# A change to a kernel

A Trainium2 kernel in raw Bass. Each change is traced through the code before it is run; then its result is given, and at the end why.

## The inputs

The reference program's inputs, by name, type and shape:

~~~text
dense_ctx: float32 [512, 16]
ids: int32 [512, 39]
tbl_0: float32 [1000, 16]
tbl_1: float32 [12500, 16]
tbl_2: float32 [1000, 16]
tbl_3: float32 [12500, 16]
tbl_4: float32 [12500, 16]
tbl_5: float32 [12500, 16]
tbl_6: float32 [125000, 16]
tbl_7: float32 [1250, 16]
tbl_8: float32 [125000, 16]
tbl_9: float32 [12500, 16]
tbl_10: float32 [1250, 16]
tbl_11: float32 [12500, 16]
tbl_12: float32 [125000, 16]
tbl_13: float32 [12500, 16]
tbl_14: float32 [1000, 16]
tbl_15: float32 [125000, 16]
tbl_16: float32 [125000, 16]
tbl_17: float32 [1000, 16]
tbl_18: float32 [1250, 16]
tbl_19: float32 [1250, 16]
tbl_20: float32 [125000, 16]
tbl_21: float32 [1000, 16]
tbl_22: float32 [125000, 16]
tbl_23: float32 [12500, 16]
tbl_24: float32 [125000, 16]
tbl_25: float32 [12500, 16]
tbl_26: float32 [1250, 16]
tbl_27: float32 [12500, 16]
tbl_28: float32 [12500, 16]
tbl_29: float32 [1000, 16]
tbl_30: float32 [1000, 16]
tbl_31: float32 [12500, 16]
tbl_32: float32 [125000, 16]
tbl_33: float32 [1000, 16]
tbl_34: float32 [1000, 16]
tbl_35: float32 [12500, 16]
tbl_36: float32 [1250, 16]
tbl_37: float32 [12500, 16]
tbl_38: float32 [125000, 16]
W_top1: float32 [272, 512]
b_top1: float32 [512]
W_top2: float32 [512, 256]
b_top2: float32 [256]
W_top3: float32 [256, 1]
L0_rec_W0: float32 [1521, 128]
L0_rec_W1: float32 [4992, 128]
~~~

## The kernel

This version passes the check below.

~~~python
from contextlib import ExitStack
import concourse.bass as bass
from concourse import mybir
F32 = mybir.dt.float32
F32R = mybir.dt.float32r
BF16 = mybir.dt.bfloat16
I32 = mybir.dt.int32
ALU = mybir.AluOpType
ACT = mybir.ActivationFunctionType
P = 128
B, NF, D, O = 512, 39, 16, 128
CTX, H1, H2 = 16, 512, 256
TILE = 128
TILES = B // TILE
PAIRS = NF * (NF + 1) // 2
KT = -(-PAIRS // P)
REM = PAIRS - (KT - 1) * P
LEAP = 32
R = 3 * NF
COLS = 512
GROUPS = TILE * D // COLS
GB = COLS // D
BB = P // D
SUB = GB // BB
MX = NF + 1
SELS = KT + 1
GS = TILES * GROUPS
M1, M2 = H1 // P, H2 // P
STEP = KT
BACK = STEP - 1
ROWS0 = 2 * NF
TURNED = R + BACK
WIN = BACK + NF + 2 * STEP
EARLY = 32
CHUNKS = 4
NR = 9
NL = 2
NE = 2
CH = GS * CHUNKS
SMALL = 1000
LOOK_S = 8
LOOK_P = SMALL // LOOK_S
def tiles_of(i):
    return (0,) if i == 0 else (2 * i - 1, 2 * i)
def right_index(c):
    return c // CHUNKS * (CHUNKS - 1) + max(c % CHUNKS - 1, 0)
def right_chunk(rc):
    return rc // (CHUNKS - 1) * CHUNKS + 1 + rc % (CHUNKS - 1)
def turns_first(q):
    return q % GROUPS == GROUPS - 1 and q < GS - 1
L2_SHARE = 6
def layer2_part(c):
    t, i = c // (GROUPS * CHUNKS) - 1, c % (GROUPS * CHUNKS) - (CHUNKS + 1)
    if t < 0 or t == TILES - 1 or i < 0:
        return None
    m0 = i * L2_SHARE
    return (t, m0, min(m0 + L2_SHARE, NF)) if m0 < NF else None
def mlp_tile(q):
    return q // GROUPS - 1 if q % GROUPS == GROUPS - 1 and q >= GROUPS else None
def turn_entries():
    tile = [[("tile", t, b) for b in range(4)] for t in range(TILES)]
    e = [[("e", q, 0)] for q in range(GS)]
    z = [[("z", q, j) for j in range(SUB)] for q in range(GS)]
    out = tile[0]
    for q in range(GS):
        out = out + (tile[q // GROUPS + 1] if turns_first(q) else []) + (z[q - 1] if q else []) + e[q]
    return out + z[GS - 1]
def field(m):
    return (m - BACK) % NF
def cin_tower(nc, A, out):
    ctx = ExitStack()
    with ctx:
        def sb(name, shape, dt=F32):
            return ctx.enter_context(nc.sbuf_tensor(name, shape, dt))
        def sem(name):
            return ctx.enter_context(nc.semaphore(name))
        def windows(ap, offset, *dims):
            return bass.AP(ap.tensor, ap.offset + offset, [ap.ap[0]] + [list(d) for d in dims])
        look = [f for f in range(NF) if A[f"tbl_{f}"].shape[0] == SMALL]
        NL1 = len(look)
        look_banks = [look[n:n + 4] for n in range(0, NL1, 4)]
        def gathered(t, f0, f1):
            return sum(1 for f in range(f0, f1) if t or f not in look)
        ident = sb("ident", [P, P])
        sel = sb("sel", [NF, SELS, P], BF16)
        pick = sb("pick", [NF, WIN], BF16)
        own = sb("own", [P, BB])
        onehot = sb("onehot", [P, SELS, WIN], BF16)
        wr = sb("wr", [R, KT, O])
        w1 = sb("w1", [P, NF, O])
        wt1 = sb("wt1", [P, 2, H1])
        wt1_ctx = sb("wt1_ctx", [CTX, H1])
        wt2 = sb("wt2", [P, M1, H2])
        wt3 = sb("wt3", [P, M2])
        b1 = sb("b1", [P, M1])
        b2 = sb("b2", [P, M2])
        ctx_t = sb("ctx_t", [CTX, B])
        ids = sb("ids", [P, TILES, NF], I32)
        emb = sb("emb", [P, NE, NF * D])
        ext = sb("ext", [P, D, P])
        turned = [sb(f"turned{p}", [TURNED, GROUPS, COLS]) for p in range(2)]
        left = [sb(f"left{p}", [R, COLS]) for p in range(NL)]
        prod0 = [sb(f"prod0{p}", [ROWS0, COLS]) for p in range(2)]
        right_all = sb("right", [P, NR * 2, COLS])
        right = [right_all[:, 2 * p:2 * p + 2, :] for p in range(NR)]
        x1_sb = [sb(f"x1_sb{p}", [P, SUB, O]) for p in range(2)]
        diag = [sb(f"diag{p}", [P, SUB, BB, MX]) for p in range(2)]
        z_all = sb("z_sb", [P, 2, MX, TILE])
        z_sb = [z_all[:, p] for p in range(2)]
        look_tbl = sb("look_tbl", [LOOK_P, NL1, LOOK_S, D])
        look_first = sb("look_first", [LOOK_P, 1], I32)
        look_first_f = sb("look_first_f", [LOOK_P, 1])
        ids_f = sb("ids_f", [P, NF])
        look_ids = sb("look_ids", [LOOK_P, NL1, TILE])
        r2_sb = sb("r2_sb", [P, TILE])
        h1_sb = sb("h1_sb", [P, M1, TILE])
        h2_sb = sb("h2_sb", [P, M2, TILE])
        y_sb = sb("y_sb", [1, B])
        from_ctx = sb("from_ctx", [P, M1, B])
        h1_sum = sb("h1_sum", [P, M1, TILE])
        warm = sb("warm", [1, 1])
        spare = right_all[:, :, :].rearrange("p a b -> p (a b)")
        w0 = spare[:, 0:KT * O]
        w0_mirror = spare[:, KT * O:2 * KT * O]
        look_hot = z_all[:, :, :, :].rearrange("p a m b -> p (a m b)")[0:LOOK_P, 0:LOOK_S * NL1 * TILE].rearrange(
            "p (s n b) -> p s n b", s=LOOK_S, b=TILE)
        w0_parts = sb("w0_parts", [P, KT, 2, O], F32R)
        place_all = sb("place", [P, 3, STEP * R], F32R)
        place = [place_all[:, p, :] for p in range(3)]
        bank = [ctx.enter_context(nc.psum_tensor(f"bank{n}", [P, 512], F32)) for n in range(8)]
        ps_x = bank[0:2]
        ps_turn = bank[2:5]
        ps_mlp = bank[5]
        ps_left = bank[6:8]
        ps_place = [bank[n][0:R, :].rearrange("r (k h o) -> r k h o", k=2, o=O) for n in range(4)]
        ps_look_ids = bank[4:7]
        ps_look = bank[4]
        ps_onehot = bank[7]
        ps_last1 = [bank[n][:, 0:TILE] for n in (6, 7, 0, 1)]
        ps_last2 = bank[2:2 + M2]
        ps_last_y = bank[4]
        turn_order = turn_entries()
        def turn_bank(*entry):
            return ps_turn[turn_order.index(entry) % 3]
        def x_bank(q):
            return ps_x[q % 2]
        s_ids = sem("s_ids")
        s_look_tbl = sem("s_look_tbl")
        s_look_first = sem("s_look_first")
        s_ids_f = sem("s_ids_f")
        s_look_ids = sem("s_look_ids")
        s_look_ids_sb = sem("s_look_ids_sb")
        s_look_hot = sem("s_look_hot")
        s_look = sem("s_look")
        s_look_emb = sem("s_look_emb")
        s_sel = sem("s_sel")
        s_ident = sem("s_ident")
        s_w0 = sem("s_w0")
        s_w1 = sem("s_w1")
        s_ctx_in = sem("s_ctx_in")
        s_wt = sem("s_wt")
        s_ps_onehot = sem("s_ps_onehot")
        s_onehot = sem("s_onehot")
        s_w0_sum = sem("s_w0_sum")
        s_w0_hi = sem("s_w0_hi")
        s_w0_lo = sem("s_w0_lo")
        s_twice = sem("s_twice")
        s_place = sem("s_place")
        s_placed = sem("s_placed")
        s_wr_a = sem("s_wr_a")
        s_wr_d = sem("s_wr_d")
        s_own = sem("s_own")
        s_ones = sem("s_ones")
        s_gather_early = [sem(f"s_gather_early{t}") for t in range(TILES)]
        s_gather = [sem(f"s_gather{t}") for t in range(TILES)]
        s_ext = sem("s_ext")
        s_ext_rest = sem("s_ext_rest")
        s_turn = sem("s_turn")
        s_turned_a = sem("s_turned_a")
        s_turned_d = sem("s_turned_d")
        s_left_in = [sem(f"s_left_in{p}") for p in range(NL)]
        s_right_in = [sem(f"s_right_in{p}") for p in range(NR)]
        s_left_ps = sem("s_left_ps")
        s_prod = sem("s_prod")
        s_l1 = sem("s_l1")
        s_x1 = sem("s_x1")
        s_m = sem("s_m")
        s_diag = sem("s_diag")
        s_z = sem("s_z")
        s_z_sb = sem("s_z_sb")
        s_r2 = sem("s_r2")
        s_r2_sb = sem("s_r2_sb")
        s_ctx = sem("s_ctx")
        s_from_ctx = sem("s_from_ctx")
        s_h1_sum = sem("s_h1_sum")
        s_h1 = sem("s_h1")
        s_h1_sb = sem("s_h1_sb")
        s_h2 = sem("s_h2")
        s_h2_sb = sem("s_h2_sb")
        s_y = sem("s_y")
        s_y_sb = sem("s_y_sb")
        s_out = sem("s_out")
        block = ctx.enter_context(nc.Block())
        @block.sync
        def _(sp):
            sp.dma_start(ids[:, :, :], A["ids"].rearrange("(t p) f -> p t f", p=P)).then_inc(s_ids, 16)
            sp.dma_start(ident[:, :], A["ident"]).then_inc(s_ident, 16)
            sp.dma_start(sel[:, :, :], A["sel"][0:NF, :, :].bitcast(BF16)).then_inc(s_sel, 16)
            for j0, j1, f0 in ((0, BACK, NF - BACK), (BACK, BACK + NF, 0), (BACK + NF, WIN, 0)):
                sp.dma_start(pick[:, j0:j1], A["sel_m"][0:NF, f0:f0 + j1 - j0].bitcast(BF16)).then_inc(s_sel, 16)
            sp.dma_start(w0, A["w0"].rearrange("p k o -> p (k o)")).then_inc(s_w0, 16)
            sp.dma_start(w0_mirror, A["w0_mirror"].rearrange("p k o -> p (k o)")).then_inc(s_w0, 16)
            for n, f in enumerate(look):
                sp.dma_start(look_tbl[:, n, :, :], A[f"tbl_{f}"].rearrange("(p s) d -> p s d", s=LOOK_S)).then_inc(s_look_tbl, 16)
            sp.dma_start(wt1_ctx[:, :], A["wt1_ctx"]).then_inc(s_ctx_in, 16)
            sp.dma_start(ctx_t[:, :], A["ctx_t"]).then_inc(s_ctx_in, 16)
            sp.dma_start(b1[:, :], A["b1"]).then_inc(s_ctx_in, 16)
            sp.dma_start(w1[:, :, :], A["w1"]).then_inc(s_w1, 16)
            sp.dma_start(wt1[:, :, :], A["wt1"]).then_inc(s_wt, 16)
            sp.dma_start(wt2[:, :, :], A["wt2"]).then_inc(s_wt, 16)
            sp.dma_start(wt3[:, :], A["wt3"]).then_inc(s_wt, 16)
            sp.dma_start(b2[:, :], A["b2"]).then_inc(s_wt, 16)
            def load_left(q):
                t, g = divmod(q, GROUPS)
                if q >= NL:
                    sp.wait_ge(s_left_ps, q - NL + 1)
                for i in range(3):
                    sp.dma_start(left[q % NL][i * NF:(i + 1) * NF, :],
                                 turned[t % 2][BACK + STEP * i:BACK + STEP * i + NF, g, :],
                                 ).then_inc(s_left_in[q % NL], 16)
            def load_right(c):
                q, i = divmod(c, CHUNKS)
                t, g = divmod(q, GROUPS)
                rc = right_index(c)
                if rc >= NR:
                    sp.wait_ge(s_l1, right_chunk(rc - NR) + 1)
                for n, k in enumerate(tiles_of(i)):
                    sp.dma_start(right[rc % NR][0:R, n, :], turned[t % 2][k:k + R, g, :]).then_inc(s_right_in[rc % NR], 16)
            for q in range(GS):
                if q % GROUPS == 0:
                    sp.wait_ge(s_turned_a, 2 * (q // GROUPS + 1))
                    sp.wait_ge(s_turned_d, 2 * (q // GROUPS + 1))
                load_left(q)
                for i in range(1, CHUNKS):
                    load_right(q * CHUNKS + i)
            sp.wait_ge(s_y_sb, TILES)
            sp.dma_start(out.rearrange("b o -> o b"), y_sb[:, :]).then_inc(s_out, 16)
            sp.wait_ge(s_out, 16)
        @block.gpsimd
        def _(pool):
            nc.gpsimd.iota(look_first[:, :], pattern=[[0, 1]], base=0, channel_multiplier=LOOK_S).then_inc(s_look_first, 1)
            pool.wait_ge(s_ids, 16)
            for t in range(TILES):
                if t >= NE:
                    pool.wait_ge(s_ext, 3 * (t - NE + 1))
                for f in range(NF):
                    if gathered(t, f, f + 1) == 0:
                        continue
                    nc.gpsimd.indirect_dma_start(
                        out=emb[:, t % NE, f * D:(f + 1) * D], out_offset=None, in_=A[f"tbl_{f}"],
                        in_offset=bass.IndirectOffsetOnAxis(ap=ids[:, t, f:f + 1], axis=0),
                    ).then_inc(s_gather_early[t] if f < EARLY else s_gather[t], 16)
        def take_turned(copy, t, b):
            return copy(turned[t % 2][:, :, :].rearrange("r g (j d b) -> r d (g j) b", d=D, b=BB)[:, b * 4:(b + 1) * 4, :, :],
                        turn_bank("tile", t, b)[0:TURNED, :].rearrange("r (d n b) -> r d n b", d=4, b=BB))
        @block.scalar
        def _(act):
            def extend(t):
                if t:
                    act.wait_ge(s_turn, 4 * t)
                fields = emb[:, t % NE, :].rearrange("p (f d) -> p d f", d=D)
                thrice = ext[:, :, BACK:TURNED].rearrange("p d (i f) -> p i d f", i=3)
                for f0, f1, there in ((0, EARLY, s_gather_early[t]), (EARLY, NF, s_gather[t])):
                    act.wait_ge(there, 16 * gathered(t, f0, f1))
                    nc.scalar.copy(thrice[:, :, :, f0:f1], fields[:, :, f0:f1].unsqueeze(1).to_broadcast([P, 3, D, f1 - f0]),
                                   ).then_inc(s_ext, 1)
                nc.scalar.copy(ext[:, :, 0:BACK], fields[:, :, NF - BACK:NF]).then_inc(s_ext, 1)
            def take_turned_a(t):
                for b in (0, 2):
                    act.wait_ge(s_turn, 4 * t + b + 1)
                    take_turned(nc.scalar.copy, t, b).then_inc(s_turned_a, 1)
            def take_left(q):
                act.wait_ge(s_left_in[q % NL], 48 * (q // NL + 1))
                if q >= 2:
                    act.wait_ge(s_prod, (q - 1) * CHUNKS)
                nc.scalar.copy(ps_left[q % 2][0:R, :], left[q % NL][0:R, :]).then_inc(s_left_ps, 1)
            def take_x1(q):
                act.wait_ge(s_l1, (q + 1) * CHUNKS)
                nc.scalar.copy(x1_sb[q % 2][:, :, :],
                               x_bank(q)[:, :].rearrange("p (j o) -> p j o", j=SUB)).then_inc(s_x1, 1)
            def take_z(q, j):
                act.wait_ge(s_z, q * SUB + j + 1)
                t, g = divmod(q, GROUPS)
                b0 = g * GB + j * BB
                nc.scalar.copy(z_sb[t % 2][:, :, b0:b0 + BB].rearrange("n m b -> n b m"),
                               turn_bank("z", q, j)[:, 0:BB * MX].rearrange("n (b m) -> n b m", m=MX)).then_inc(s_z_sb, 1)
            def take_r2(t):
                act.wait_ge(s_r2, t + 1)
                nc.scalar.copy(r2_sb[:, :], ps_mlp[:, 0:TILE]).then_inc(s_r2_sb, 1)
            def take_h1(t):
                act.wait_ge(s_h1_sum, t + 1)
                nc.scalar.activation(h1_sb[:, :, :], h1_sum[:, :, :], ACT.Relu).then_inc(s_h1_sb, 1)
            def take_h2(t):
                act.wait_ge(s_h2, t + 1)
                for m in range(M2):
                    last = nc.scalar.activation(h2_sb[:, m, :], ps_mlp[:, m * TILE:(m + 1) * TILE], ACT.Relu,
                                                bias=b2[:, m:m + 1])
                last.then_inc(s_h2_sb, 1)
            def take_y(t):
                act.wait_ge(s_y, t + 1)
                nc.scalar.copy(y_sb[:, t * TILE:(t + 1) * TILE], ps_mlp[0:1, 0:TILE]).then_inc(s_y_sb, 1)
            act.wait_ge(s_ids, 16)
            nc.scalar.copy(warm[:, :], ids[0:1, 0, 0:1])
            for n, fields in enumerate(look_banks):
                act.wait_ge(s_look_ids, NL1)
                nc.scalar.copy(look_ids[:, 4 * n:4 * n + len(fields), :],
                               ps_look_ids[n][0:LOOK_P, 0:len(fields) * TILE].rearrange("p (n b) -> p n b", b=TILE),
                               ).then_inc(s_look_ids_sb, 1)
            act.wait_ge(s_w0_sum, 1)
            nc.scalar.copy(w0_parts[:, :, 0, :], w0.rearrange("p (k o) -> p k o", o=O)).then_inc(s_w0_hi, 1)
            act.wait_ge(s_ctx_in, 16 * 3)
            for m in range(M1):
                act.wait_ge(s_ctx, m + 1)
                nc.scalar.activation(from_ctx[:, m, :], bank[m][:, :], ACT.Identity,
                                     bias=b1[:, m:m + 1]).then_inc(s_from_ctx, 1)
            act.wait_ge(s_look, 1)
            for n, f in enumerate(look):
                nc.scalar.copy(emb[:, 0, f * D:(f + 1) * D], ps_look[:, n * D:(n + 1) * D]).then_inc(s_look_emb, 1)
            act.wait_ge(s_look_emb, NL1)
            act.wait_ge(s_placed, 2 * KT)
            for n, ps in enumerate(ps_place):
                k0, k1 = 2 * n, min(2 * n + 2, KT)
                nc.scalar.copy(wr[:, k0:k1, :], ps[:, 0:k1 - k0, 0, :]).then_inc(s_wr_a, 1)
            extend(0)
            take_turned_a(0)
            take_left(0)
            act.wait_ge(s_wt, 16 * 4)
            for q in range(GS):
                for i in range(CHUNKS):
                    c = q * CHUNKS + i
                    if q > 0:
                        if i == 0:
                            take_x1(q - 1)
                    if i == 0 and turns_first(q):
                        extend(q // GROUPS + 1)
                        take_turned_a(q // GROUPS + 1)
                    if i == 1 and q < GS - 1:
                        take_left(q + 1)
                    if q > 0 and 1 <= i < 3:
                        take_z(q - 1, 2 * i - 2)
                        take_z(q - 1, 2 * i - 1)
                    before = layer2_part(c - 1) if c else None
                    if before and before[2] == NF:
                        take_r2(before[0])
                    t = mlp_tile(q)
                    if t is not None and i == 2:
                        take_h1(t)
                    if t is not None and i == 3:
                        take_h2(t)
                    if q and mlp_tile(q - 1) is not None and i == 0:
                        take_y(mlp_tile(q - 1))
            take_x1(GS - 1)
            take_y(TILES - 2)
            for j in range(SUB):
                take_z(GS - 1, j)
            take_r2(TILES - 1)
            for m in range(M1):
                act.wait_ge(s_h1, TILES - 1 + m + 1)
                nc.scalar.activation(h1_sb[:, m, :], ps_last1[m], ACT.Relu, bias=b1[:, m:m + 1]).then_inc(s_h1_sb, 1)
            for m in range(M2):
                act.wait_ge(s_h2, TILES - 1 + m + 1)
                nc.scalar.activation(h2_sb[:, m, :], ps_last2[m][:, 0:TILE], ACT.Relu,
                                     bias=b2[:, m:m + 1]).then_inc(s_h2_sb, 1)
            act.wait_ge(s_y, TILES)
            nc.scalar.copy(y_sb[:, B - TILE:B], ps_last_y[0:1, 0:TILE]).then_inc(s_y_sb, 1)
        @block.vector
        def _(dve):
            def take_turned_d(t):
                for b in (1, 3):
                    dve.wait_ge(s_turn, 4 * t + b + 1)
                    take_turned(nc.vector.tensor_copy, t, b).then_inc(s_turned_d, 1)
            def multiply(c):
                if c >= CH:
                    return
                q, i = divmod(c, CHUNKS)
                t, g = divmod(q, GROUPS)
                if i == 0:
                    dve.wait_ge(s_left_ps, q + 1)
                    if q >= 2:
                        dve.wait_ge(s_l1, (q - 2) * CHUNKS + 1)
                    nc.vector.tensor_tensor(prod0[q % 2][:, :], turned[t % 2][0:ROWS0, g, :], ps_left[q % 2][0:ROWS0, :],
                                            ALU.mult).then_inc(s_prod, 1)
                    return
                rc = right_index(c)
                dve.wait_ge(s_right_in[rc % NR], 32 * (rc // NR + 1))
                nc.vector.tensor_tensor(right[rc % NR][0:R], right[rc % NR][0:R],
                                        ps_left[q % 2][0:R, :].unsqueeze(1).to_broadcast([R, 2, COLS]),
                                        ALU.mult).then_inc(s_prod, 1)
            def spread(q, j):
                if j == 0:
                    dve.wait_ge(s_m, q + 1)
                if q >= 2:
                    dve.wait_ge(s_z, (q - 2) * SUB + j + 1)
                e_m = turn_bank("e", q, 0)[:, j * NF:(j + 1) * NF].unsqueeze(1)
                nc.vector.tensor_tensor(diag[q % 2][:, j, :, 0:NF], e_m.to_broadcast([P, BB, NF]),
                                        own[:, :].unsqueeze(2).to_broadcast([P, BB, NF]),
                                        ALU.mult).then_inc(s_diag, 1)
            def add_ctx(t):
                dve.wait_ge(s_h1, t + 1)
                nc.vector.tensor_tensor(h1_sum[:, :, :], ps_mlp[:, :].rearrange("p (m b) -> p m b", m=M1),
                                        from_ctx[:, :, t * TILE:(t + 1) * TILE], ALU.add).then_inc(s_h1_sum, 1)
            def meet(k2):
                r = P if k2 < KT - 1 else REM
                for n, (a, b) in enumerate(((0, k2 + 1), (k2 + 1, 0))):
                    e = 2 * k2 + n
                    if e >= 3:
                        dve.wait_ge(s_placed, e - 2)
                    to = place[e % 3][0:r, :]
                    last = nc.vector.tensor_tensor(to.rearrange("p (k i m) -> p k i m", k=STEP, i=3),
                                                   windows(onehot[0:r, a, :], BACK, (0, STEP), (STEP, 3), (1, NF)),
                                                   windows(ps_onehot[0:r, b * WIN:(b + 1) * WIN], 0,
                                                           (1, STEP), (0, 3), (1, NF)), ALU.mult)
                    if n:
                        last.then_inc(s_twice, 1)
                        dve.wait_ge(s_twice, k2 + 1)
                        last = nc.vector.tensor_tensor(to[:, BACK * R:BACK * R + NF], to[:, BACK * R:BACK * R + NF].bitcast(F32),
                                                       to[:, BACK * R:BACK * R + NF].bitcast(F32), ALU.subtract)
                    last.then_inc(s_place, 1)
            dve.wait_ge(s_ids, 16)
            nc.vector.tensor_copy(ids_f[:, :], ids[:, 0, :]).then_inc(s_ids_f, 1)
            dve.wait_ge(s_look_first, 1)
            nc.vector.tensor_copy(look_first_f[:, :], look_first[:, :]).then_inc(s_ids_f, 1)
            nc.vector.memset(ext[:, :, TURNED:P], 0.0).then_inc(s_ext_rest, 1)
            dve.wait_ge(s_ident, 16)
            nc.vector.tensor_reduce(own[:, :], ident[:, :].rearrange("p (d c) -> p c d", c=BB), mybir.AxisListType.X,
                                    ALU.add).then_inc(s_own, 1)
            dve.wait_ge(s_own, 1)
            for p in range(2):
                nc.vector.tensor_copy(diag[p][:, :, :, NF:MX],
                                      own[:, :].unsqueeze(1).unsqueeze(3).to_broadcast([P, SUB, BB, 1]),
                                      ).then_inc(s_ones, 1)
            dve.wait_ge(s_ps_onehot, 1)
            nc.vector.tensor_copy(onehot[:, :, :], ps_onehot[:, 0:SELS * WIN].rearrange("p (k f) -> p k f", f=WIN),
                                  ).then_inc(s_onehot, 1)
            dve.wait_ge(s_look_ids_sb, len(look_banks))
            dve.wait_ge(s_ids_f, 2)
            for n in range(LOOK_S):
                nc.vector.tensor_scalar(look_hot[:, n, :, :], look_ids[:, :, :], float(n), look_first_f[:, :],
                                        ALU.subtract, ALU.is_equal).then_inc(s_look_hot, 1)
            dve.wait_ge(s_w0, 16 * 2)
            nc.vector.tensor_tensor(w0, w0, w0_mirror, ALU.add).then_inc(s_w0_sum, 1)
            dve.wait_ge(s_onehot, 1)
            meet(0)
            dve.wait_ge(s_w0_hi, 1)
            dve.wait_ge(s_w0_sum, 1)
            nc.vector.tensor_tensor(w0_parts[:, :, 1, :], w0.rearrange("p (k o) -> p k o", o=O),
                                    w0_parts[:, :, 0, :].bitcast(F32), ALU.subtract).then_inc(s_w0_lo, 1)
            for k2 in range(1, KT):
                meet(k2)
            dve.wait_ge(s_placed, 2 * KT)
            for n, ps in enumerate(ps_place):
                k0, k1 = 2 * n, min(2 * n + 2, KT)
                dve.wait_ge(s_wr_a, n + 1)
                nc.vector.tensor_tensor(wr[:, k0:k1, :], wr[:, k0:k1, :], ps[:, 0:k1 - k0, 1, :], ALU.add).then_inc(s_wr_d, 1)
            take_turned_d(0)
            dve.wait_ge(s_from_ctx, M1)
            for c in range(3):
                multiply(c)
            for q in range(GS):
                for i in range(CHUNKS):
                    c = q * CHUNKS + i
                    if q > 0 and i == 0:
                        for j in range(SUB):
                            spread(q - 1, j)
                    if i == 0 and turns_first(q):
                        take_turned_d(q // GROUPS + 1)
                    if i == 2 and mlp_tile(q) is not None:
                        add_ctx(mlp_tile(q))
                    multiply(c + 3)
            for j in range(SUB):
                spread(GS - 1, j)
        @block.tensor
        def _(pe):
            def take_turn(*entry):
                e = turn_order.index(entry)
                if e >= 3:
                    kind, n, j = turn_order[e - 3]
                    if kind == "tile":
                        pe.wait_ge(s_turned_d if j % 2 else s_turned_a, 2 * n + j // 2 + 1)
                    elif kind == "e":
                        pe.wait_ge(s_diag, (n + 1) * SUB)
                    else:
                        pe.wait_ge(s_z_sb, n * SUB + j + 1)
                return turn_bank(*entry)
            def turn_tile(t):
                for b in range(4):
                    ps = take_turn("tile", t, b)
                    if b == 0:
                        pe.wait_ge(s_ext, 3 * (t + 1))
                    for d in range(4):
                        last = nc.tensor.transpose(ps[:, d * TILE:(d + 1) * TILE], ext[:, b * 4 + d, :], ident[:, :])
                    last.then_inc(s_turn, 1)
            def layer1(c):
                q, i = divmod(c, CHUNKS)
                x = x_bank(q)
                r = R if i else ROWS0
                if i == 0 and q >= 2:
                    pe.wait_ge(s_x1, q - 1)
                pe.wait_ge(s_prod, c + 1)
                for n, k in enumerate(tiles_of(i)):
                    prod = right[right_index(c) % NR][0:r, n, :] if i else prod0[q % 2][:, :]
                    for j in range(SUB):
                        last = nc.tensor.matmul(x[:, j * O:(j + 1) * O], prod[:, j * P:(j + 1) * P], wr[0:r, k, :],
                                                start=(k == 0 and j == 0), stop=(k == KT - 1 and j == SUB - 1))
                last.then_inc(s_l1, 1)
            def turn_e(q):
                t, g = divmod(q, GROUPS)
                ps = take_turn("e", q, 0)
                for j in range(SUB):
                    last = nc.tensor.transpose(ps[:, j * NF:(j + 1) * NF], turned[t % 2][0:NF, g, j * P:(j + 1) * P],
                                               ident[0:NF, 0:NF])
                last.then_inc(s_m, 1)
            def interact(q, j):
                if j == 0:
                    pe.wait_ge(s_x1, q + 1)
                pe.wait_ge(s_diag, q * SUB + j + 1)
                nc.tensor.matmul(take_turn("z", q, j)[:, 0:BB * MX], x1_sb[q % 2][:, j, :],
                                 diag[q % 2][:, j, :, :].rearrange("p b m -> p (b m)"),
                                 start=True, stop=True).then_inc(s_z, 1)
            def layer2(t, m0, m1):
                if m0 == 0:
                    pe.wait_ge(s_z_sb, (t + 1) * (GROUPS * SUB))
                    if t:
                        pe.wait_ge(s_y_sb, t)
                for m in range(m0, m1):
                    last = nc.tensor.matmul(ps_mlp[:, 0:TILE], w1[:, field(m), :], z_sb[t % 2][:, m, :],
                                            start=(m == 0), stop=(m == NF - 1))
                if m1 == NF:
                    last.then_inc(s_r2, 1)
            def hidden1(t):
                pe.wait_ge(s_r2_sb, t + 1)
                for m in range(M1):
                    o, w = ps_mlp[:, m * TILE:(m + 1) * TILE], slice(m * P, (m + 1) * P)
                    nc.tensor.matmul(o, wt1[:, 0, w], z_sb[t % 2][:, NF, :], start=True, stop=False)
                    last = nc.tensor.matmul(o, wt1[:, 1, w], r2_sb[:, :], start=False, stop=True)
                last.then_inc(s_h1, 1)
            def hidden2(t):
                pe.wait_ge(s_h1_sb, t + 1)
                for m in range(M2):
                    for c in range(M1):
                        last = nc.tensor.matmul(ps_mlp[:, m * TILE:(m + 1) * TILE], wt2[:, c, m * P:(m + 1) * P],
                                                h1_sb[:, c, :], start=(c == 0), stop=(c == M1 - 1))
                last.then_inc(s_h2, 1)
            def output(t):
                pe.wait_ge(s_h2_sb, t + 1)
                for c in range(M2):
                    last = nc.tensor.matmul(ps_mlp[0:1, 0:TILE], wt3[:, c:c + 1], h2_sb[:, c, :],
                                            start=(c == 0), stop=(c == M2 - 1))
                last.then_inc(s_y, 1)
            pe.wait_ge(s_ident, 16)
            pe.wait_ge(s_ids_f, 2)
            for n, f in enumerate(look):
                nc.tensor.matmul(ps_look_ids[n // 4][0:LOOK_P, n % 4 * TILE:(n % 4 + 1) * TILE],
                                 ids_f[:, f:f + 1].to_broadcast([P, LOOK_P]), ident[:, :],
                                 start=True, stop=True).then_inc(s_look_ids, 1)
            pe.wait_ge(s_sel, 16 * 4)
            for k in range(SELS):
                last = nc.tensor.matmul(ps_onehot[:, k * WIN:(k + 1) * WIN], sel[:, k, :], pick[:, :],
                                        start=True, stop=True)
            last.then_inc(s_ps_onehot, 1)
            pe.wait_ge(s_ctx_in, 16 * 3)
            for m in range(M1):
                nc.tensor.matmul(bank[m][:, :], wt1_ctx[:, m * P:(m + 1) * P], ctx_t[:, :],
                                 start=True, stop=True).then_inc(s_ctx, 1)
            pe.wait_ge(s_look_ids_sb, len(look_banks))
            pe.wait_ge(s_look_tbl, 16 * NL1)
            for i in range(LOOK_S):
                pe.wait_ge(s_look_hot, i + 1)
                for n in range(NL1):
                    last = nc.tensor.matmul(ps_look[:, n * D:(n + 1) * D], look_hot[:, i, n, :], look_tbl[:, n, i, :],
                                            start=(i == 0 and n == 0), stop=(i == LOOK_S - 1 and n == NL1 - 1))
            last.then_inc(s_look, 1)
            pe.wait_ge(s_from_ctx, M1)
            pe.wait_ge(s_w0_lo, 1)
            for e in range(2 * KT):
                k2 = e // 2
                r = P if k2 < KT - 1 else REM
                pe.wait_ge(s_place, e + 1)
                for k in range(KT):
                    last = nc.tensor.matmul(ps_place[k // 2][:, k % 2].rearrange("r h o -> r (h o)"),
                                            place[e % 3][0:r, k * R:(k + 1) * R],
                                            w0_parts[0:r, k2, :, :].rearrange("p h o -> p (h o)"),
                                            start=(e == 0 and k % 2 == 0),
                                            stop=(e == 2 * KT - 1 and (k % 2 == 1 or k == KT - 1)))
                last.then_inc(s_placed, 1)
            pe.wait_ge(s_ident, 16)
            pe.wait_ge(s_ext_rest, 1)
            pe.wait_ge(s_ones, 2)
            pe.wait_ge(s_wr_d, len(ps_place))
            turn_tile(0)
            pe.wait_ge(s_w1, 16)
            pe.wait_ge(s_wt, 16 * 4)
            for q in range(GS):
                if turns_first(q):
                    turn_tile(q // GROUPS + 1)
                for i in range(CHUNKS):
                    c = q * CHUNKS + i
                    layer1(c)
                    if q > 0 and 1 <= i < 3:
                        interact(q - 1, 2 * i - 2)
                        interact(q - 1, 2 * i - 1)
                    if i == 3:
                        turn_e(q)
                    part = layer2_part(c)
                    if part:
                        layer2(*part)
                    t = mlp_tile(q)
                    if t is not None:
                        if i == 1:
                            hidden1(t)
                        if i == 2:
                            hidden2(t)
                        if i == 3:
                            output(t)
            t = TILES - 1
            w1_part = [slice(m * P, (m + 1) * P) for m in range(M1)]
            for m in range(M1 - 1):
                nc.tensor.matmul(ps_last1[m], wt1_ctx[:, w1_part[m]], ctx_t[:, t * TILE:B], start=True, stop=False)
            for j in range(SUB):
                interact(GS - 1, j)
            nc.tensor.matmul(ps_last1[M1 - 1], wt1_ctx[:, w1_part[M1 - 1]], ctx_t[:, t * TILE:B], start=True, stop=False)
            layer2(t, 0, NF)
            for m in range(M1):
                nc.tensor.matmul(ps_last1[m], wt1[:, 0, w1_part[m]], z_sb[t % 2][:, NF, :], start=False, stop=False)
            pe.wait_ge(s_r2_sb, TILES)
            for m in range(M1):
                nc.tensor.matmul(ps_last1[m], wt1[:, 1, w1_part[m]], r2_sb[:, :], start=False, stop=True).then_inc(s_h1, 1)
            for m in range(M2):
                for c in range(M1):
                    if m == 0:
                        pe.wait_ge(s_h1_sb, TILES - 1 + c + 1)
                    last = nc.tensor.matmul(ps_last2[m][:, 0:TILE], wt2[:, c, m * P:(m + 1) * P], h1_sb[:, c, :],
                                            start=(c == 0), stop=(c == M1 - 1))
                last.then_inc(s_h2, 1)
            for c in range(M2):
                pe.wait_ge(s_h2_sb, TILES - 1 + c + 1)
                last = nc.tensor.matmul(ps_last_y[0:1, 0:TILE], wt3[:, c:c + 1], h2_sb[:, c, :],
                                        start=(c == 0), stop=(c == M2 - 1))
            last.then_inc(s_y, 1)
_TABLES = [f"tbl_{f}" for f in range(NF)]
def _places():
    return ([[(row, k)] for k in range(KT - 1) for row in range(P)]
            + [[(row + LEAP * place, KT - 1) for place in range(3)] for row in range(REM)])
def _left(row):
    low = 3 * LEAP
    return row % LEAP if row < low else LEAP + (row - low) % (NF - LEAP)
_PAIRS = [(m, n) for n in range(NF) for m in range(n + 1)]
def _first_order():
    return {place: pair for pair, places in zip(_PAIRS, _places()) for place in places}
def _shared_order():
    room = [[] for _ in range(NF)]
    for places in _places():
        room[_left(places[0][0])].append(places)
    taken = [[] for _ in range(NF)]
    def put(pair, tried):
        for m in pair:
            if m not in tried:
                tried.add(m)
                if len(taken[m]) < len(room[m]):
                    taken[m].append(pair)
                    return True
                for other in list(taken[m]):
                    if put(other, tried):
                        taken[m].remove(other)
                        taken[m].append(pair)
                        return True
        return False
    for pair in _PAIRS:
        placed = put(pair, set())
        assert placed
    return {place: (left, n if m == left else m) for left in range(NF)
            for (m, n), places in zip(taken[left], room[left]) for place in places}
def _laid_out(inputs):
    import numpy as np
    a = {name: np.ascontiguousarray(inputs[name]) for name in ["ids"] + _TABLES}
    c = {}
    w = np.asarray(inputs["L0_rec_W0"])
    orders = {"w0": _shared_order(), "w0f": _first_order()}
    for name, order in orders.items():
        rows = np.zeros((P, KT, O), w.dtype)
        mirror = np.zeros((P, KT, O), w.dtype)
        for (row, k), (m, n) in order.items():
            rows[row, k] = w[m * NF + n]
            if m != n:
                mirror[row, k] = w[n * NF + m]
        a[name], a[name + "_mirror"] = rows, mirror
    a["w1"] = np.ascontiguousarray(np.asarray(inputs["L0_rec_W1"]).reshape(NF, O, O).transpose(1, 0, 2))
    wt1 = np.asarray(inputs["W_top1"])
    a["wt1"] = np.ascontiguousarray(wt1[:2 * O].reshape(2, P, H1).transpose(1, 0, 2))
    a["wt1_ctx"] = np.ascontiguousarray(wt1[2 * O:])
    a["wt2"] = np.ascontiguousarray(np.asarray(inputs["W_top2"]).reshape(M1, P, H2).transpose(1, 0, 2))
    a["wt3"] = np.ascontiguousarray(np.asarray(inputs["W_top3"]).reshape(M2, P).T)
    a["b1"] = np.ascontiguousarray(np.asarray(inputs["b_top1"]).reshape(M1, P).T)
    a["b2"] = np.ascontiguousarray(np.asarray(inputs["b_top2"]).reshape(M2, P).T)
    a["ctx_t"] = np.ascontiguousarray(np.asarray(inputs["dense_ctx"]).T)
    one = 0x3F80
    sel = np.zeros((R, SELS, P), np.uint16)
    sel_first = np.zeros((R, 2 * KT, P), np.uint16)
    for part in range(3):
        for row in range(P):
            sel[part * NF + _left(row), 0, row] = one
        for (row, k), pair in orders["w0"].items():
            sel[part * NF + pair[1], k + 1, row] = one
        for (row, k), pair in orders["w0f"].items():
            sel_first[part * NF + pair[1], k, row] = one
            sel_first[part * NF + pair[0], KT + k, row] = one
    c["sel"], c["sel_first"] = sel, sel_first
    sel_m = np.zeros((R, NF), np.uint16)
    for row in range(R):
        sel_m[row, row % NF] = one
    c["sel_m"] = sel_m
    own = np.zeros((P, BB), np.float32)
    own[np.arange(P), np.arange(P) // D] = 1
    c["own"] = own
    c["ident"] = np.eye(P, dtype=np.float32)
    c["ident16"] = np.eye(P, dtype=np.uint16) * one
    a.update(c)
    return a
def kernel(**inputs):
    import concourse.bacc as _bacc
    from concourse.bass_utils import run_bass_kernel_spmd as _run
    nc = _bacc.Bacc("TRN2", target_bir_lowering=False, num_devices=1)
    arrays, args = {}, {}
    for name, a in _laid_out(inputs).items():
        arrays[f"in_{name}"] = a
        args[name] = nc.dram_tensor(f"in_{name}", a.shape, mybir.dt.from_np(a.dtype), kind="ExternalInput").ap()
    y = nc.dram_tensor("out_y", (B, 1), F32, kind="ExternalOutput").ap()
    cin_tower(nc, args, y)
    return _run(nc, [arrays], core_ids=[0]).results[0]["out_y"]
~~~

## The check

Each version is built for the chip and then run in the instruction-level simulator with its race detector on. The run must end, and the outputs must be finite and agree with the reference within bounds. A version can fail by a data race, a semaphore race, a deadlock, NaN or inf, wrong values, a read of memory that it has not written, or a refusal by the build. The simulator fills memory that was never written with NaN and refuses most reads of bytes that still belong to an earlier tile. The race detector takes semaphore waits and drains, with what follows from them, as order. Queue order serves between TensorE's matmuls and transposes, except in the row-tile case below; on another engine it does not order a compute instruction's write after an earlier compute instruction's read, whatever the distance. It also counts as data races, when nothing orders them, two engines on one PSUM bank and 32-partition quadrant, reads included; two matmuls from different row tiles of one tiling mode into one bank and quadrant; and two Pool instructions in which different Q7 cores both read or both write the same 16 partitions, the cores being counted from each operand's start partition. A wait on an engine's compute instruction covers its earlier compute instructions. Most reads of SBUF or PSUM bytes last written under another tensor's name are refused, padding included.

## Change 1, to the kernel above

~~~diff
--- before.py
+++ after.py
@@ -32,6 +32,7 @@
 TURNED = R + BACK
 WIN = BACK + NF + 2 * STEP
 EARLY = 32
+ALONE = 26
 CHUNKS = 4
 NR = 9
 NL = 2
@@ -40,6 +41,7 @@
 SMALL = 1000
 LOOK_S = 8
 LOOK_P = SMALL // LOOK_S
+PARTS = 3
 def tiles_of(i):
     return (0,) if i == 0 else (2 * i - 1, 2 * i)
 def right_index(c):
@@ -97,7 +99,7 @@
         ctx_t = sb("ctx_t", [CTX, B])
         ids = sb("ids", [P, TILES, NF], I32)
         emb = sb("emb", [P, NE, NF * D])
-        ext = sb("ext", [P, D, P])
+        ext = sb("ext", [P, D, TURNED])
         turned = [sb(f"turned{p}", [TURNED, GROUPS, COLS]) for p in range(2)]
         left = [sb(f"left{p}", [R, COLS]) for p in range(NL)]
         prod0 = [sb(f"prod0{p}", [ROWS0, COLS]) for p in range(2)]
@@ -107,11 +109,14 @@
         diag = [sb(f"diag{p}", [P, SUB, BB, MX]) for p in range(2)]
         z_all = sb("z_sb", [P, 2, MX, TILE])
         z_sb = [z_all[:, p] for p in range(2)]
-        look_tbl = sb("look_tbl", [LOOK_P, NL1, LOOK_S, D])
         look_first = sb("look_first", [LOOK_P, 1], I32)
         look_first_f = sb("look_first_f", [LOOK_P, 1])
         ids_f = sb("ids_f", [P, NF])
-        look_ids = sb("look_ids", [LOOK_P, NL1, TILE])
+        z_room = [z_all[0:LOOK_P, p, :, :].rearrange("p m b -> p (m b)") for p in range(2)]
+        look_tbl = z_room[1][:, 0:NL1 * LOOK_S * D].rearrange("p (n s d) -> p n s d", s=LOOK_S, d=D)
+        look_ids = z_room[1][:, NL1 * LOOK_S * D:NL1 * (LOOK_S * D + TILE)].rearrange("p (n b) -> p n b", b=TILE)
+        look_parts = z_room[1][:, NL1 * (LOOK_S * D + TILE):NL1 * (LOOK_S * D + TILE) + NL1 * LOOK_S * PARTS * D // 2].bitcast(
+            BF16).rearrange("p (n s a d) -> p n s a d", s=LOOK_S, a=PARTS, d=D)
         r2_sb = sb("r2_sb", [P, TILE])
         h1_sb = sb("h1_sb", [P, M1, TILE])
         h2_sb = sb("h2_sb", [P, M2, TILE])
@@ -122,8 +127,7 @@
         spare = right_all[:, :, :].rearrange("p a b -> p (a b)")
         w0 = spare[:, 0:KT * O]
         w0_mirror = spare[:, KT * O:2 * KT * O]
-        look_hot = z_all[:, :, :, :].rearrange("p a m b -> p (a m b)")[0:LOOK_P, 0:LOOK_S * NL1 * TILE].rearrange(
-            "p (s n b) -> p s n b", s=LOOK_S, b=TILE)
+        look_hot = z_room[0][:, 0:LOOK_S * NL1 * TILE // 2].bitcast(BF16).rearrange("p (s n b) -> p s n b", s=LOOK_S, b=TILE)
         w0_parts = sb("w0_parts", [P, KT, 2, O], F32R)
         place_all = sb("place", [P, 3, STEP * R], F32R)
         place = [place_all[:, p, :] for p in range(3)]
@@ -149,6 +153,8 @@
         s_look_first = sem("s_look_first")
         s_ids_f = sem("s_ids_f")
         s_look_ids = sem("s_look_ids")
+        s_look_part = sem("s_look_part")
+        s_look_rest = sem("s_look_rest")
         s_look_ids_sb = sem("s_look_ids_sb")
         s_look_hot = sem("s_look_hot")
         s_look = sem("s_look")
@@ -172,9 +178,8 @@
         s_own = sem("s_own")
         s_ones = sem("s_ones")
         s_gather_early = [sem(f"s_gather_early{t}") for t in range(TILES)]
-        s_gather = [sem(f"s_gather{t}") for t in range(TILES)]
+        s_gather = [{f: sem(f"s_gather{t}_{f}") for f in range(ALONE, NF) if gathered(t, f, f + 1)} for t in range(TILES)]
         s_ext = sem("s_ext")
-        s_ext_rest = sem("s_ext_rest")
         s_turn = sem("s_turn")
         s_turned_a = sem("s_turned_a")
         s_turned_d = sem("s_turned_d")
@@ -259,7 +264,7 @@
                     nc.gpsimd.indirect_dma_start(
                         out=emb[:, t % NE, f * D:(f + 1) * D], out_offset=None, in_=A[f"tbl_{f}"],
                         in_offset=bass.IndirectOffsetOnAxis(ap=ids[:, t, f:f + 1], axis=0),
-                    ).then_inc(s_gather_early[t] if f < EARLY else s_gather[t], 16)
+                    ).then_inc(s_gather_early[t] if f < ALONE else s_gather[t][f], 16)
         def take_turned(copy, t, b):
             return copy(turned[t % 2][:, :, :].rearrange("r g (j d b) -> r d (g j) b", d=D, b=BB)[:, b * 4:(b + 1) * 4, :, :],
                         turn_bank("tile", t, b)[0:TURNED, :].rearrange("r (d n b) -> r d n b", d=4, b=BB))
@@ -270,8 +275,11 @@
                     act.wait_ge(s_turn, 4 * t)
                 fields = emb[:, t % NE, :].rearrange("p (f d) -> p d f", d=D)
                 thrice = ext[:, :, BACK:TURNED].rearrange("p d (i f) -> p i d f", i=3)
-                for f0, f1, there in ((0, EARLY, s_gather_early[t]), (EARLY, NF, s_gather[t])):
-                    act.wait_ge(there, 16 * gathered(t, f0, f1))
+                act.wait_ge(s_gather_early[t], 16 * gathered(t, 0, ALONE))
+                for f0, f1 in ((0, EARLY), (EARLY, NF)):
+                    for f in range(max(f0, ALONE), f1):
+                        if gathered(t, f, f + 1):
+                            act.wait_ge(s_gather[t][f], 16)
                     nc.scalar.copy(thrice[:, :, :, f0:f1], fields[:, :, f0:f1].unsqueeze(1).to_broadcast([P, 3, D, f1 - f0]),
                                    ).then_inc(s_ext, 1)
                 nc.scalar.copy(ext[:, :, 0:BACK], fields[:, :, NF - BACK:NF]).then_inc(s_ext, 1)
@@ -316,6 +324,11 @@
                 nc.scalar.copy(look_ids[:, 4 * n:4 * n + len(fields), :],
                                ps_look_ids[n][0:LOOK_P, 0:len(fields) * TILE].rearrange("p (n b) -> p n b", b=TILE),
                                ).then_inc(s_look_ids_sb, 1)
+            act.wait_ge(s_look_tbl, 16 * NL1)
+            for i in range(PARTS):
+                if i:
+                    act.wait_ge(s_look_rest, i)
+                nc.scalar.copy(look_parts[:, :, :, i, :], look_tbl[:, :, :, :]).then_inc(s_look_part, 1)
             act.wait_ge(s_w0_sum, 1)
             nc.scalar.copy(w0_parts[:, :, 0, :], w0.rearrange("p (k o) -> p k o", o=O)).then_inc(s_w0_hi, 1)
             act.wait_ge(s_ctx_in, 16 * 3)
@@ -323,9 +336,6 @@
                 act.wait_ge(s_ctx, m + 1)
                 nc.scalar.activation(from_ctx[:, m, :], bank[m][:, :], ACT.Identity,
                                      bias=b1[:, m:m + 1]).then_inc(s_from_ctx, 1)
-            act.wait_ge(s_look, 1)
-            for n, f in enumerate(look):
-                nc.scalar.copy(emb[:, 0, f * D:(f + 1) * D], ps_look[:, n * D:(n + 1) * D]).then_inc(s_look_emb, 1)
             act.wait_ge(s_look_emb, NL1)
             act.wait_ge(s_placed, 2 * KT)
             for n, ps in enumerate(ps_place):
@@ -430,7 +440,6 @@
             nc.vector.tensor_copy(ids_f[:, :], ids[:, 0, :]).then_inc(s_ids_f, 1)
             dve.wait_ge(s_look_first, 1)
             nc.vector.tensor_copy(look_first_f[:, :], look_first[:, :]).then_inc(s_ids_f, 1)
-            nc.vector.memset(ext[:, :, TURNED:P], 0.0).then_inc(s_ext_rest, 1)
             dve.wait_ge(s_ident, 16)
             nc.vector.tensor_reduce(own[:, :], ident[:, :].rearrange("p (d c) -> p c d", c=BB), mybir.AxisListType.X,
                                     ALU.add).then_inc(s_own, 1)
@@ -447,6 +456,12 @@
             for n in range(LOOK_S):
                 nc.vector.tensor_scalar(look_hot[:, n, :, :], look_ids[:, :, :], float(n), look_first_f[:, :],
                                         ALU.subtract, ALU.is_equal).then_inc(s_look_hot, 1)
+            for i in range(PARTS - 1):
+                dve.wait_ge(s_look_part, i + 1)
+                if i == 0:
+                    dve.wait_ge(s_look_tbl, 16 * NL1)
+                nc.vector.tensor_tensor(look_tbl[:, :, :, :], look_tbl[:, :, :, :], look_parts[:, :, :, i, :],
+                                        ALU.subtract).then_inc(s_look_rest, 1)
             dve.wait_ge(s_w0, 16 * 2)
             nc.vector.tensor_tensor(w0, w0, w0_mirror, ALU.add).then_inc(s_w0_sum, 1)
             dve.wait_ge(s_onehot, 1)
@@ -457,6 +472,12 @@
                                     w0_parts[:, :, 0, :].bitcast(F32), ALU.subtract).then_inc(s_w0_lo, 1)
             for k2 in range(1, KT):
                 meet(k2)
+                if k2 == 2:
+                    dve.wait_ge(s_look, 1)
+                    for n, f in enumerate(look):
+                        nc.vector.tensor_reduce(emb[:, 0, f * D:(f + 1) * D],
+                                                ps_look[:, n * PARTS * D:(n + 1) * PARTS * D].rearrange("b (a d) -> b d a", d=D),
+                                                mybir.AxisListType.X, ALU.add).then_inc(s_look_emb, 1)
             dve.wait_ge(s_placed, 2 * KT)
             for n, ps in enumerate(ps_place):
                 k0, k1 = 2 * n, min(2 * n + 2, KT)
@@ -498,8 +519,16 @@
                     if b == 0:
                         pe.wait_ge(s_ext, 3 * (t + 1))
                     for d in range(4):
-                        last = nc.tensor.transpose(ps[:, d * TILE:(d + 1) * TILE], ext[:, b * 4 + d, :], ident[:, :])
+                        last = nc.tensor.transpose(ps[0:TURNED, d * TILE:(d + 1) * TILE], ext[:, b * 4 + d, :], ident[:, :])
                     last.then_inc(s_turn, 1)
+            def keep_on(t, f0):
+                for f, there in s_gather[t].items():
+                    if f >= f0:
+                        pe.wait_ge(there, 16)
+                        for m in range(3):
+                            nc.tensor.matmul(ps_mlp[:, :], w0_parts[:, 0, 0, :],
+                                             w0_parts[:, 2 * m:2 * m + 2, :, :].rearrange("p k h o -> p (k h o)"),
+                                             start=True, stop=True)
             def layer1(c):
                 q, i = divmod(c, CHUNKS)
                 x = x_bank(q)
@@ -573,11 +602,12 @@
                 nc.tensor.matmul(bank[m][:, :], wt1_ctx[:, m * P:(m + 1) * P], ctx_t[:, :],
                                  start=True, stop=True).then_inc(s_ctx, 1)
             pe.wait_ge(s_look_ids_sb, len(look_banks))
-            pe.wait_ge(s_look_tbl, 16 * NL1)
+            pe.wait_ge(s_look_part, PARTS)
             for i in range(LOOK_S):
                 pe.wait_ge(s_look_hot, i + 1)
                 for n in range(NL1):
-                    last = nc.tensor.matmul(ps_look[:, n * D:(n + 1) * D], look_hot[:, i, n, :], look_tbl[:, n, i, :],
+                    last = nc.tensor.matmul(ps_look[:, n * PARTS * D:(n + 1) * PARTS * D], look_hot[:, i, n, :],
+                                            look_parts[:, n, i, :, :].rearrange("p a d -> p (a d)"),
                                             start=(i == 0 and n == 0), stop=(i == LOOK_S - 1 and n == NL1 - 1))
             last.then_inc(s_look, 1)
             pe.wait_ge(s_from_ctx, M1)
@@ -594,14 +624,16 @@
                                             stop=(e == 2 * KT - 1 and (k % 2 == 1 or k == KT - 1)))
                 last.then_inc(s_placed, 1)
             pe.wait_ge(s_ident, 16)
-            pe.wait_ge(s_ext_rest, 1)
             pe.wait_ge(s_ones, 2)
             pe.wait_ge(s_wr_d, len(ps_place))
+            keep_on(0, ALONE)
             turn_tile(0)
             pe.wait_ge(s_w1, 16)
             pe.wait_ge(s_wt, 16 * 4)
             for q in range(GS):
                 if turns_first(q):
+                    if q < GROUPS:
+                        keep_on(1, EARLY + 1)
                     turn_tile(q // GROUPS + 1)
                 for i in range(CHUNKS):
                     c = q * CHUNKS + i
~~~

### Trace

1. The hunks, in order.
- Constants `ALONE = 26` and `PARTS = 3` are added.
- `ext` shrinks from `[P, D, P]` to `[P, D, TURNED]`.
- `look_tbl` and `look_ids` lose their own tensors. They and the new bf16 `look_parts` become views of `z_room[1]`. `look_hot` becomes a bf16 view of `z_room[0]`.
- New semaphores are `s_look_part`, `s_look_rest` and a dict of semaphores per tile in `s_gather`. `s_ext_rest` goes.
- The gather increments and the waits in `extend` change to per-field ones.
- ACT adds three table copies and loses the copy of `ps_look` into `emb`.
- DVE loses the `ext` memset, adds two subtracts, and adds the `tensor_reduce` of `ps_look` after `meet(2)`.
- PE transposes into `ps[0:TURNED]`, adds `keep_on` into `ps_mlp` (bank 5), and does the look matmuls in bf16 at 48 columns per field. It drops the `s_ext_rest` wait.

2. Constants. PAIRS = 780, KT = 7, REM = 12, R = 117, BACK = 6, TURNED = 123, GROUPS = 4, GS = 16, TILES = 4, MX = 40.

3. Room in the views. Each `z_room` is 40·128 = 5120 fp32 per partition. `look_hot` takes 8·NL1·128/2 = 512·NL1. The other half takes 128·NL1 for the table, 128·NL1 for the ids and 192·NL1 for the parts, 448·NL1 in all. The old `look_hot` took 1024·NL1 of 10240, so the passing code already bounds NL1 at 10. That gives 5120 and 4480, both inside. `ps_look` needs 48·NL1 ≤ 480 columns of 512. SBUF use falls.

4. Semaphore count. There are at most 4·13 = 52 for gathers, 4 early ones, 11 for left and right, and about 53 others: near 120, under the 256 that the Trainium skill gives per NeuronCore.

5. `ext` without the tail. `thrice` covers columns 6..122 (3·39) and the last copy covers 0..5, so all 123 are written. The transpose has K = 128, M = 123, N = 128 and output `ps[0:123]`. `take_turned` reads only `[0:TURNED]`, so no unwritten partition is read. The memset's only wait, `s_ext_rest`, is gone with it.

6. Gathers. For t = 1 the early semaphore gets 26·16 and ACT waits for 416, the full total. Fields 26..31 are waited for before the copy of 0..31, and 32..38 before the copy of 32..38. The third copy reads 33..38, already awaited. For t = 0 the look fields have no semaphore, and `gathered` filters both the dict and the wait. Each single semaphore gets one increment of 16, so no partial count can pass. Pool's wait for `emb` reuse, `s_ext >= 3`, is unchanged.

7. Splitting the table. Could DVE overwrite what ACT still reads?
- ACT copy 0 waits `s_look_tbl` in full and increments part to 1.
- DVE subtract 0 waits part 1 and sets rest to 1.
- ACT copy 1 waits rest 1 and sets part to 2.
- DVE subtract 1 waits part 2, which follows rest 1, so its read of DVE's own earlier write is ordered through ACT.
- ACT copy 2 waits rest 2 and sets part to 3. PE waits `s_look_part, PARTS`.

The chain is fully serial. `look_parts[:, :, :, i, :]` has three free dims, as many as `meet` already uses. The in-place subtract has identical input and output patterns.

8. Precision. Parts are bf16(x), bf16(x−hi) and bf16 of the rest, about 24 bits together. `look_hot` holds 0 or 1, exact in bf16. Its comparison is done in fp32 on ids up to 999 before the output cast. The matmuls add in fp32 in PSUM and the reduce writes fp32. Values stay right, and no low-precision accumulation output exists.

9. Look matmuls. `look_parts[:, n, i, :, :]` is 48 contiguous bf16 and K = 125 for both operands. Only (i=0, n=0) has start. Field 1's first matmul finds cleared bits and overwrites, as the Trainium skill's PSUM page states for disjoint columns. Later i values add. `"b (a d) -> b d a"` with d = 16 puts the three parts innermost, so X sums exactly them.

10. Bank 4. DVE reads it after `s_look`. PE is then writing banks 0..3 for placement, then bank 5. Its next bank 4 write is turn entry 2, after `s_wr_d` 4, whose increments follow the reduces on DVE, and after `s_ext` 3. ACT's earlier read of the ids in bank 4 precedes `s_look_ids_sb`, which PE awaits before the look matmuls. No conflict.

11. Is there a cycle?
- DVE after the subtracts: w0 sum, `meet(0)`, wait `s_w0_hi`.
- ACT reaches `s_w0_hi` after its three copies, which need only rest 1 and 2. Then come the `from_ctx` copies, needing PE's ctx matmuls, which precede PE's look waits.
- PE: look, then `s_from_ctx`, `s_w0_lo`, placement.
- DVE `meet(2)` (e = 4, 5) waits placed 2 and 3. PE can supply these once place 1..3 exist, and those come from `meet(0)` and `meet(1)`.
- `s_look` was incremented before any placement.
- ACT waits `s_look_emb` only after its `from_ctx` copies, so PE is not held.

The order completes. `meet(6)`, e = 12 and 13, waits placed 10 and 11 and involves ACT nowhere.

12. Reuse of z bytes. The first `take_z` on ACT comes after `s_look_emb` = NL1, from DVE instructions that follow `s_look` from PE. That covers PE's reads of `look_hot` and `look_parts` and DVE's reads of `look_ids` and `look_tbl`. The views carry the name `z_sb` throughout, and `layer2` reads columns that `take_z` wrote whole after `s_z_sb` 16·(t+1). The DMA into `look_tbl` and ACT's `look_ids` copy touch disjoint columns.

13. `emb` columns of look fields. DVE writes them and ACT reads them after `s_look_emb`. Tile 2 gathers overwrite them after `s_ext >= 3`, which follows ACT's read. Closed.

14. `keep_on`. Its operands are `w0_parts[:, 0, 0, :]` (128 columns) and k pairs (0,1), (2,3), (4,5), giving 2·2·128 = 512 columns, one bank. Both are float32r, as in placement. All are written before `s_w0_lo`, which follows `s_w0_hi`, and never overwritten; they do not lie in `right_all`. Can bank 5 meet another user? ids copies from it, if any, ended before `s_look_ids_sb`. The first call is before tile 0's turn and the second at q = 3 (c = 12) only, since `q < GROUPS`. `layer2` first uses the bank at c = 21 with start set, and no engine reads it between. PE to PE writes are K = 128 throughout, so queue order serves. Hidden and output groups each start afresh, so the leftover products cannot leak.

15. Does `keep_on(1, 33)` hang? It waits for fields 33..38 of tile 1, issued by Pool with no wait because NE = 2. No.

16. Operand legality. The fp32-to-bf16 bitcast is on a contiguous last dim with an even byte start, the part offset being 256·NL1 words. Whether the builder takes a size-changing bitcast on this view cannot be settled from the printed lines, but nothing printed speaks against it.

17. Weighing. No fault follows from any step. The riskiest new access is the table, ids and parts sharing `z_sb` with later `take_z` writes; it is closed by `act.wait_ge(s_look_emb, NL1)` behind DVE's `dve.wait_ge(s_look, 1)`. The remaining doubt is the bitcast. The forecast is a pass.

Verdict before the run: it passes the check (chance of passing: 87 in 100).

### Result

The version passed the check. It also gave the right result on a Trainium2 chip.

## Why change 1 passed

A near version failed with a semaphore race:

~~~text
SemaphoreRace: PE (I-1674) waits for semaphore $129 s_gather_early0 >= 336, which can be met by Pool (I-291) (incremented it to 16), Pool (I-294) (incremented it to 32), Pool (I-297) (incremented it to 48), Pool (I-300) (incremented it to 64), Pool (I-303) (incremented it to 80), Pool (I-306) (incremented it to 96), Pool (I-309) (incremented it to 112), Pool (I-312) (incremented it to 128), Pool (I-315) (incremented it to 144), Pool (I-318) (incremented it to 160), Pool (I-321) (incremented it to 176), Pool (I-324) (incremented it to 192), Pool (I-327) (incremented it to 208), Pool (I-330) (incremented it to 224), Pool (I-333) (incremented it to 240), Pool (I-336) (incremented it to 256), Po [cut]
~~~

From that version to this one (the hunks that bear on the fault; one other is left out):

~~~diff
--- before.py
+++ after.py
@@ -33,4 +33,5 @@
 WIN = BACK + NF + 2 * STEP
 EARLY = 32
+ALONE = 26
 CHUNKS = 4
 NR = 9
@@ -178,5 +179,5 @@
         s_ones = sem("s_ones")
         s_gather_early = [sem(f"s_gather_early{t}") for t in range(TILES)]
-        s_gather = [sem(f"s_gather{t}") for t in range(TILES)]
+        s_gather = [{f: sem(f"s_gather{t}_{f}") for f in range(ALONE, NF) if gathered(t, f, f + 1)} for t in range(TILES)]
         s_ext = sem("s_ext")
         s_turn = sem("s_turn")
@@ -264,5 +265,5 @@
                         out=emb[:, t % NE, f * D:(f + 1) * D], out_offset=None, in_=A[f"tbl_{f}"],
                         in_offset=bass.IndirectOffsetOnAxis(ap=ids[:, t, f:f + 1], axis=0),
-                    ).then_inc(s_gather_early[t] if f < EARLY else s_gather[t], 16)
+                    ).then_inc(s_gather_early[t] if f < ALONE else s_gather[t][f], 16)
         def take_turned(copy, t, b):
             return copy(turned[t % 2][:, :, :].rearrange("r g (j d b) -> r d (g j) b", d=D, b=BB)[:, b * 4:(b + 1) * 4, :, :],
@@ -275,6 +276,9 @@
                 fields = emb[:, t % NE, :].rearrange("p (f d) -> p d f", d=D)
                 thrice = ext[:, :, BACK:TURNED].rearrange("p d (i f) -> p i d f", i=3)
-                for f0, f1, there in ((0, EARLY, s_gather_early[t]), (EARLY, NF, s_gather[t])):
-                    act.wait_ge(there, 16 * gathered(t, f0, f1))
+                act.wait_ge(s_gather_early[t], 16 * gathered(t, 0, ALONE))
+                for f0, f1 in ((0, EARLY), (EARLY, NF)):
+                    for f in range(max(f0, ALONE), f1):
+                        if gathered(t, f, f + 1):
+                            act.wait_ge(s_gather[t][f], 16)
                     nc.scalar.copy(thrice[:, :, :, f0:f1], fields[:, :, f0:f1].unsqueeze(1).to_broadcast([P, 3, D, f1 - f0]),
                                    ).then_inc(s_ext, 1)
@@ -518,8 +522,8 @@
                         last = nc.tensor.transpose(ps[0:TURNED, d * TILE:(d + 1) * TILE], ext[:, b * 4 + d, :], ident[:, :])
                     last.then_inc(s_turn, 1)
-            def keep_on(t):
-                for there, n0, n1 in ((s_gather_early[t], gathered(t, 0, EARLY) - 5, gathered(t, 0, EARLY)), (s_gather[t], 0, gathered(t, EARLY, NF) - 1)):
-                    for n in range(n0, n1):
-                        pe.wait_ge(there, 16 * (n + 1))
+            def keep_on(t, f0):
+                for f, there in s_gather[t].items():
+                    if f >= f0:
+                        pe.wait_ge(there, 16)
                         for m in range(3):
                             nc.tensor.matmul(ps_mlp[:, :], w0_parts[:, 0, 0, :],
@@ -623,5 +627,5 @@
             pe.wait_ge(s_ones, 2)
             pe.wait_ge(s_wr_d, len(ps_place))
-            keep_on(0)
+            keep_on(0, ALONE)
             turn_tile(0)
             pe.wait_ge(s_w1, 16)
~~~

The easiest place to break is `keep_on`, where PE waits for single gathers so that it can issue filler matmuls between them. Each gather of field 26 or later now increments its own semaphore, `s_gather[t][f]`, once by 16. `pe.wait_ge(there, 16)` therefore needs that whole DMA. The shared `s_gather_early[t]` is awaited only by ACT, at its full total `16 * gathered(t, 0, ALONE)`.

The near version waited on the shared counter at `16 * (n + 1)` five times, the first four gathers short of its total and the last at it. Its message shows PE waiting for `s_gather_early0 >= 336`, that is 21 gathers, and lists Pool increments that can meet it. Several DMAs were in flight on that semaphore with more increments still to come, so different sets could reach 336.

The message implies the rule that one wait must not be meetable by different increments; it does not state it in words. The Trainium skill's DMA page gives the ground: engines finish independently, and DMAs in flight that share a semaphore can fill each other's count.

`keep_on` reads only `w0_parts`, so an early pass there would probably change timing, not values; the near version on a chip was not run.

The trace in hindsight. Step 6 decided it: one increment of 16 per single semaphore, and the early one awaited only at its full total, 416 for tile 1. Step 15 looked at the PE waits in `keep_on` only for a hang, so the closure there comes from step 6's general sentence. Step 17 ranked the shared `z_sb` bytes as the riskiest access; the near version shows that the gather counts were the closer danger.

Step 16 left open whether the builder takes the size-changing bitcast; the pass settles that for this kernel. Step 4's total recounts to at most 52 + 4 + 11 + 53 = 120.

To carry over. When a change makes an engine wait for individual DMAs out of several in flight, check that each such wait has its own semaphore, or that each increment of a shared one that the wait does not count is ordered after the wait or after the increments that it counts; a wait at the full total leaves none uncounted.
